# A change to a kernel

A Trainium2 kernel in raw Bass for eight cores. Each change is traced through the code before it is run; then its result is given, and at the end why.

## The inputs

From the reference program:

~~~python
kernel_name = 'mk_recurrent_d1_jaxref_r8_49a0fe'
_drawn_inputs = setup_inputs
def setup_inputs(seed: int=0):
    np.random.seed(seed)
    _w = jnp.asarray
    def _L0_attn_setup():
        import jax, jax.numpy as jnp
        import numpy as np
        EMBED = 128
        HEADS = 16
        SPARSITY = 4
        B, S = (2, 256)
        def _mask(seq_len):
            i = jnp.arange(seq_len)[:, None]
            j = jnp.arange(seq_len)[None, :]
            upper = j > i
            return upper | upper & ((j - i) % SPARSITY != 0)
        key = jax.random.key(seed)
        k0, k1, k2, k3, k4 = jax.random.split(key, 5)
        E = EMBED
        x = jax.random.normal(k0, (B, S, E), jnp.float32)
        in_proj_w = jax.random.normal(k1, (3 * E, E), jnp.float32) * E ** (-0.5)
        in_proj_b = jax.random.normal(k2, (3 * E,), jnp.float32) * 0.02
        out_proj_w = jax.random.normal(k3, (E, E), jnp.float32) * E ** (-0.5)
        out_proj_b = jax.random.normal(k4, (E,), jnp.float32) * 0.02
        return {'x': x, 'in_proj_w': in_proj_w, 'in_proj_b': in_proj_b, 'out_proj_w': out_proj_w, 'out_proj_b': out_proj_b}
    _L0_attn_in = _L0_attn_setup()
    def _L0_ffn_setup():
        import jax, jax.numpy as jnp
        import numpy as np
        from jax import lax
        B, L, D, E, K, DFF = (4, 256, 128, 8, 2, 256)
        key = jax.random.key(seed)
        k1, k2, k3, k4, k5 = jax.random.split(key, 5)
        s = 0.02
        return {'x': jax.random.normal(k1, (B, L, D), dtype=jnp.float32), 'Wr': jax.random.normal(k2, (D, E), dtype=jnp.float32) * s, 'Wg': jax.random.normal(k3, (E, D, DFF), dtype=jnp.float32) * s, 'Wu': jax.random.normal(k4, (E, D, DFF), dtype=jnp.float32) * s, 'Wd': jax.random.normal(k5, (E, DFF, D), dtype=jnp.float32) * s}
    _L0_ffn_in = _L0_ffn_setup()
    _d = {'L0_attn_x': _L0_attn_in['x'], 'L0_attn_in_proj_w': _L0_attn_in['in_proj_w'], 'L0_attn_in_proj_b': _L0_attn_in['in_proj_b'], 'L0_attn_out_proj_w': _L0_attn_in['out_proj_w'], 'L0_attn_out_proj_b': _L0_attn_in['out_proj_b'], 'L0_ffn_Wr': _L0_ffn_in['Wr'], 'L0_ffn_Wg': _L0_ffn_in['Wg'], 'L0_ffn_Wu': _L0_ffn_in['Wu'], 'L0_ffn_Wd': _L0_ffn_in['Wd']}
    _x0 = _d['L0_attn_x']
    _d['L0_attn_x'] = jax.random.normal(jax.random.fold_in(jax.random.key(seed), 1), (2, 1024, 128), dtype=_x0.dtype)
    del _x0
    return _d
def setup_inputs(seed=0):
    import zlib
    import numpy as np
    out = dict(_drawn_inputs(seed))
    spreads = {}
    factors = {'L0_attn_in_proj_w': 8.0,
     'L0_attn_in_proj_b': 8.0,
     'L0_attn_out_proj_w': 8.0,
     'L0_attn_out_proj_b': 182.482,
     'L0_ffn_Wr': 8.0,
     'L0_ffn_Wg': 8.0,
     'L0_ffn_Wu': 8.0,
     'L0_ffn_Wd': 8.0}
    for name, (base, spread) in spreads.items():
        noise = np.random.default_rng([zlib.crc32(name.encode()), seed]).standard_normal(out[name].shape)
        drawn = base * np.exp(spread * noise) if base else spread * noise
        out[name] = jnp.asarray(drawn.astype(out[name].dtype))
    for name, factor in factors.items():
        out[name] = (out[name] * factor).astype(out[name].dtype)
    return out
~~~

## The kernel

This version passes the check below. Parts that the changes do not touch are left out, as marked.

~~~python
from contextlib import ExitStack
import concourse.bass as bass
from concourse import mybir
F32 = mybir.dt.float32
BF16 = mybir.dt.bfloat16
ALU = mybir.AluOpType
ACT = mybir.ActivationFunctionType
X = mybir.AxisListType.X
P = 128
CORES = 8
B, S, E = 2, 1024, 128
H, D = 16, 8
SHARE = CORES // B
OWN = P // SHARE
BLOCKS = S // P
TOK = BLOCKS * OWN
TILES = TOK // P
G = 4
GROUPS = H // G
CH = 512
EXPERTS, DFF = 8, 256
FC = DFF // P
STEPS = EXPERTS * FC
PARTS = 3
SLOTS = 8
ONES_SLOT = 6
HALF = SLOTS * D
PAIRS = H // 2
# ... lines 29 to 44 stand in the diff
WARMING = 72
GATES = 4
WARM_AT_END = 9
PROBS = 4
A_UNITS = [[(1, 0, 512, True, 0)], [(2, 0, 512, False, 0)], [(3, 0, 512, False, 0)],
# ... lines 50 to 52 left out
B_UNITS = [[0], [1], [2], [3, 6, 7], [4, 5]]
NA, NB = len(A_UNITS), len(B_UNITS)
def width(kb):
    return TOK - kb * OWN
def columns(unit):
    at, found = 0, {}
    for kb in unit:
        found[kb] = at
        at += 2 * width(kb)
    return found, at
B_AT = [columns(unit)[0] for unit in B_UNITS]
B_COLS = [columns(unit)[1] for unit in B_UNITS]
def spaced(first, last, count):
    return [first + (last - first) * i / max(count - 1, 1) for i in range(count)]
EARLY = 6
# ... lines 68 to 88 stand in the diff
        for n, at in enumerate(times):
            timed.append((at, (kind, n)))
            later = LAG.get(kind, ())
            timed += [(at + lag, (other, n)) for other, lag in zip(later[::2], later[1::2])]
    for g in range(GROUPS):
        timed.append((AT["pv"][(g + 1) * NB - 1] + 0.2, ("raw", g)))
# ... lines 95 to 97 left out
UPS_LAST = ORDER.index(("up", STEPS - 1))
PAIR_OF = {}
for n, what in enumerate(UNITS):
    free = FIRST_PAIRS if ORDER.index(what) < UPS_LAST + 4 else FIRST_PAIRS + (GU_PAIR,)
# ... lines 102 to 108 stand in the diff
            return ctx.enter_context(nc.sbuf_tensor(name, shape, dt))
        def sem(name):
            return ctx.enter_context(nc.semaphore(name))
        ps = ctx.enter_context(nc.psum_tensor("ps", [P, 8, CH], F32))
        x_sb = sb("x_sb", [P, BLOCKS, E])
        xn = sb("xn", [P, BLOCKS, E])
# ... lines 115 to 122 stand in the diff
        w_d = sb("w_d", [P, EXPERTS, FC, E])
        ident = sb("ident", [P, P])
        ident_h = sb("ident_h", [P, P], BF16)
        rank = sb("rank", [P, EXPERTS])
        pick = sb("pick", [PARTS * EXPERTS, EXPERTS], BF16)
        masks_h = sb("masks_h", [P, 2 * P], BF16)
        bn = sb("bn", [P, BLOCKS, 6])
        mv = sb("mv", [P, BLOCKS, 2])
        stat = sb("stat", [P, 6, BLOCKS])
        warm = sb("warm", [P, 4])
        k_rest = sb("k_rest", [P, S])
        q_rest = sb("q_rest", [P, TOK])
        terms = sb("terms", [P, SLOTS, S + TOK], BF16)
        k_terms, q_terms = terms[:, :, 0:S], terms[:, :, S:]
        rows = sb("rows", [P, PAIRS, S + TOK], BF16)
        v_all = sb("v_all", [P, BLOCKS, H, VW])
        mx = sb("mx", [P, 2, 2, 2, 4])
        top = sb("top", [P, 2, 4, 2])
# ... lines 141 to 147 stand in the diff
        rt = sb("rt", [P, 8, TILES, EXPERTS])
        rs = sb("rs", [P, 8, TILES])
        combine = sb("combine", [P, TILES, EXPERTS])
        combine_parts = sb("combine_parts", [P, TILES, TERM], BF16)
        combine_t = sb("combine_t", [TERM, TOK], BF16)
        wide_combine = sb("wide_combine", [P, EXPERTS, TOK])
        gate = sb("gate", [P, GATES, TOK])
        up_sb = sb("up_sb", [P, GATES, TOK])
        hid = sb("hid", [P, EXPERTS, FC, TOK])
        z_t = sb("z_t", [P, TOK])
        silu_e = sb("silu_e", [P, TOK])
# ... lines 159 to 168 stand in the diff
        ident_ready = sem("ident_ready")
        terms_set = sem("terms_set")
        own_ready = sem("own_ready")
        pool_step = sem("pool_step")
        parts_set = sem("parts_set")
        masks_ready = sem("masks_ready")
        pick_ready = sem("pick_ready")
# ... lines 176 to 182 stand in the diff
        xnt_ready = [sem(f"xnt_ready{i}") for i in range(2)]
        k_done = sem("k_done")
        q_done = sem("q_done")
# ... lines 186 to 203 left out
        combine_t_ready = sem("combine_t_ready")
# ... lines 205 to 209 left out
        qk_loaded = [sem(f"qk_loaded{g}") for g in range(1, GROUPS)]
        a_scored = sem("a_scored")
        turned = sem("turned")
# ... lines 213 to 220 left out
        raw_copied = sem("raw_copied")
# ... lines 222 to 226 left out
        up_copied = sem("up_copied")
        hid_ready = sem("hid_ready")
        scaled = sem("scaled")
# ... lines 230 to 237 stand in the diff
        own_t = xn_t[:, :].rearrange("p (k s) -> p k s", s=P)[:, :, 0:OWN]
        def unit_used(what):
            return (a_used if what[0] == "a" else exp_done, what[1] + 1)
        def turn_bank_wait(engine, what):
            n = TURN_USES.index(what)
# ... lines 243 to 246 left out
            read = {"down": sum_done, "turn_max": maxima_placed, "turn_raw": normalised,
                    "combine": combine_t_ready, "wide": wide_copied}[kind]
# ... lines 249 to 251 left out
        turn_bank = ps[:, TURN_BANK, 0:TOK]
        max_turned = turn_bank.bitcast(BF16)
        raw_turned = turn_bank.rearrange("p (t h s) -> p t h s", t=TILES, s=SLOT)
        combine_bank = ps[0:TERM, TURN_BANK, 0:TOK // 2].bitcast(BF16)
        @block.sync
        def _(sp):
# ... lines 258 to 263 stand in the diff
                sp.dma_start(w_d[:, i * 4:(i + 1) * 4, :, :], w_down[i]).then_inc(down_loaded[i], 16)
            def spread(pair, columns, loaded):
                dims = slice(pair * 2 * D, (pair + 1) * 2 * D)
                sp.dma_start(rows[:, pair, columns], terms[dims, :, columns]).then_inc(loaded, 16)
            sp.wait_ge(terms_set, 1)
            sp.wait_ge(k_low, 1)
            sp.wait_ge(k_again, 1)
            sp.wait_ge(k_copied, 1)
            for pair in range(G // 2):
                spread(pair, slice(0, CH), k0_loaded)
            sp.wait_ge(q_low, 1)
            for pair in range(G // 2):
                spread(pair, slice(S, S + TOK), q_loaded)
            sp.wait_ge(k_low, 2)
            sp.wait_ge(k_again, 2)
            sp.wait_ge(k_copied, 2)
            for pair in range(G // 2):
                spread(pair, slice(CH, S), k1_loaded)
            for g in range(1, GROUPS):
                for pair in range(g * G // 2, (g + 1) * G // 2):
                    spread(pair, slice(0, S + TOK), qk_loaded[g - 1])
                if g < 3:
# ... lines 286 to 292 stand in the diff
        def _(pool):
            nc.gpsimd.memset(ident_h[:, :], 0.0)
            nc.gpsimd.memset(ident[:, :], 0.0).then_inc(pool_step, 1)
            pool.wait_ge(pool_step, 1)
            for m in (ident_h, ident):
# ... lines 298 to 302 left out
            ones = [ident_h[0:PARTS * EXPERTS, m * EXPERTS:(m + 1) * EXPERTS] for m in range(PARTS)]
            nc.gpsimd.tensor_tensor(pick[:, :], ones[0], ones[1], ALU.add).then_inc(pick_ready, 1)
            pool.wait_ge(pick_ready, 1)
            nc.gpsimd.tensor_tensor(pick[:, :], pick[:, :], ones[2], ALU.add).then_inc(pick_ready, 1)
            nc.gpsimd.memset(k_terms[:, ONES_SLOT, :], -1.0)
# ... lines 308 to 314 stand in the diff
                pool.wait_ge(k_high, c + 1)
                nc.gpsimd.tensor_copy(k_terms[:, 3:6:2, at], k_terms[:, 0, at].unsqueeze(1).to_broadcast([P, 2, CH]))\
                  .then_inc(k_copied, 1)
            for what in ORDER:
                if what[0] == "hid":
                    s = what[1]
                    pool.wait_ge(up_copied, s + 1)
                    nc.gpsimd.tensor_tensor(hid[:, s // FC, s % FC, :], gate[:, s % GATES, :], up_sb[:, s % GATES, :],
                                            ALU.mult).then_inc(hid_ready, 1)
                elif what[0] == "scale":
                    e = what[1]
                    pool.wait_ge(hid_ready, (e + 1) * FC)
                    pool.wait_ge(wide_copied, e // 2 + 1)
# ... lines 328 to 349 stand in the diff
                nc.scalar.activation(k_terms[:, 0, chunk(c)], ps[:, K_BANKS[c], :], ACT.Identity, bias=b_qk[:, 1:2])\
                  .then_inc(k_high, 1)
            def mid_k(c):
                act.wait_ge(k_cut, c + 1)
                nc.scalar.activation(k_terms[:, 1, chunk(c)], k_rest[:, chunk(c)], ACT.Copy).then_inc(k_mid, 1)
            high_k(0)
            act.wait_ge(q_done, 1)
            nc.scalar.activation(q_terms[:, 0:3, :], ps[:, Q_BANK, 0:TOK].unsqueeze(1).to_broadcast([P, 3, TOK]),
                                 ACT.Identity, bias=b_qk[:, 0:1]).then_inc(q_high, 1)
# ... lines 359 to 361 left out
            nc.scalar.activation(q_terms[:, 3:5, :], q_rest[:, :].unsqueeze(1).to_broadcast([P, 2, TOK]), ACT.Copy).then_inc(q_mid, 1)
            mid_k(1)
            act.wait_ge(logits_cut, 1)
            nc.scalar.activation(rt[:, 1, :, :], rt[:, 0, :, :], ACT.Exp).then_inc(router_exp, 1)
            for what in ORDER:
                if what[0] == "combine":
                    act.wait_ge(combine_turned, 1)
                    nc.scalar.activation(combine_t[:, :], combine_bank, ACT.Copy).then_inc(combine_t_ready, 1)
                elif what[0] == "wide":
                    j = what[1]
                    act.wait_ge(wide_done, j + 1)
                    nc.scalar.activation(wide_combine[:, 2 * j:2 * j + 2, :],
                                         ps[:, TURN_BANK, :].rearrange("p (e s) -> p e s", e=2), ACT.Copy)\
                      .then_inc(wide_copied, 1)
                elif what[0] == "relu":
# ... lines 377 to 380 left out
                    nc.scalar.activation(gate[:, s % GATES, :], ps[:, UP_BANKS[s], 0:TOK], ACT.Relu)
                    nc.scalar.activation(up_sb[:, s % GATES, :], ps[:, UP_BANKS[s], TOK:2 * TOK], ACT.Copy)\
                      .then_inc(up_copied, 1)
                elif what[0] == "exp":
                    n, u, pair = what[1], what[1] % NB, PAIR_OF["b", what[1]]
                    act.wait_ge(b_scored, n + 1)
                    if n >= PROBS:
                        act.wait_ge(pv_done, n - PROBS + 1)
                    nc.scalar.activation(probs[:, n % PROBS, :, 0:B_COLS[u]], ps[:, pair:pair + 2, 0:B_COLS[u]], ACT.Exp,
                                         scale=SCALE).then_inc(exp_done, 1)
# ... lines 391 to 399 stand in the diff
            for t in range(TILES):
                act.wait_ge(context_turned, t + 1)
                nc.scalar.activation(context_t[:, t * P:(t + 1) * P], ps[:, CONTEXT_BANKS[t], 0:P], ACT.Copy)\
                  .then_inc(context_t_ready, 1)
        @block.vector
        def _(dve):
            steps = [0]
            def link(ins):
                steps[0] += 1
                ins.then_inc(dve_step, 1)
                dve.wait_ge(dve_step, steps[0])
            nc.vector.memset(warm[:, 3:4], EPS)
            nc.vector.memset(warm[:, 0:1], 1.0).then_inc(warm_ready, 1)
            for e in range(EXPERTS):
                nc.vector.memset(rank[:, e:e + 1], float(EXPERTS - e))
            nc.vector.memset(v_all[:, :, :, D:VW], 1.0)
            link(nc.vector.memset(mx[:, :, :, :, :], 4 * MASKED))
            for i in range(2):
                dve.wait_ge(x_loaded[i], 16)
                for k in range(i * HB, (i + 1) * HB):
                    last = nc.vector.bn_stats(bn[:, k, :], x_sb[:, k, :])
            link(last)
# ... lines 422 to 429 stand in the diff
                                                op0=ALU.mult, op1=ALU.mult))
            link(nc.vector.scalar_tensor_tensor(out=stat[:, 0, :], in0=stat[:, 5, :], scalar=1.5, in1=stat[:, 3, :],
# ... lines 432 to 445 stand in the diff
                nc.vector.scalar_tensor_tensor(out=k_rest[:, at], in0=ps[:, K_BANKS[c], :], scalar=b_qk[:, 1:2],
                                               in1=k_terms[:, 0, at], op0=ALU.add, op1=ALU.subtract).then_inc(k_cut, 1)
            def low(c):
                at = slice(c * CH, (c + 1) * CH)
                dve.wait_ge(k_mid, c + 1)
                nc.vector.tensor_tensor(k_terms[:, 2, at], k_rest[:, at], k_terms[:, 1, at], ALU.subtract)\
                  .then_inc(k_low, 1)
            def again(c):
                at = slice(c * CH, (c + 1) * CH)
                nc.vector.tensor_copy(k_terms[:, 4, at], k_terms[:, 1, at]).then_inc(k_again, 1)
            def wide(a):
                return a.unsqueeze(2).to_broadcast([P, TILES, EXPERTS])
            def router():
                rank_w = rank[:, :].unsqueeze(1).to_broadcast([P, TILES, EXPERTS])
# ... lines 460 to 466 left out
                lg = ps[:, TURN_BANK, 0:TILES * EXPERTS].rearrange("p (t e) -> p t e", e=EXPERTS)
# ... lines 468 to 470 left out
                nc.vector.tensor_tensor(rt[:, 0, :, :], lg, wide(rs[:, 0, :]), ALU.subtract).then_inc(logits_cut, 1)
# ... lines 472 to 491 left out
                then(nc.vector.scalar_tensor_tensor(out=rt[:, 5, :, :], in0=rt[:, 4, :, :], scalar=-2.0, in1=p,
                                                    op0=ALU.mult, op1=ALU.add))
# ... lines 494 to 499 left out
                nc.vector.tensor_tensor(rt[:, 7, :, :], rt[:, 4, :, :], rt[:, 6, :, :], ALU.add)
                then(nc.vector.tensor_tensor(rs[:, 5, :], rs[:, 1, :], rs[:, 3, :], ALU.add))
                yield
                before()
                nc.vector.reciprocal(rs[:, 6, :], rs[:, 5, :])
                then(nc.vector.tensor_tensor(rt[:, 2, :, :], rt[:, 7, :, :], p, ALU.mult))
# ... lines 506 to 508 left out
                nc.vector.tensor_tensor(combine[:, :, :], rt[:, 2, :, :], wide(rs[:, 6, :]), ALU.mult)
                then(nc.vector.tensor_tensor(combine_part(0), rt[:, 2, :, :], wide(rs[:, 6, :]), ALU.mult))
                yield
                before()
                nc.vector.tensor_tensor(rt[:, 3, :, :], combine[:, :, :], combine_part(0), ALU.subtract)
                then(nc.vector.tensor_tensor(combine_part(1), combine[:, :, :], combine_part(0), ALU.subtract))
                yield
                before()
                nc.vector.tensor_tensor(combine_part(2), rt[:, 3, :, :], combine_part(1), ALU.subtract)\
# ... lines 518 to 524 stand in the diff
            nc.vector.scalar_tensor_tensor(out=q_rest[:, :], in0=ps[:, Q_BANK, 0:TOK], scalar=b_qk[:, 0:1],
                                           in1=q_terms[:, 0, :], op0=ALU.add, op1=ALU.subtract).then_inc(q_cut, 1)
            low(0)
            again(0)
            cut(1)
            dve.wait_ge(q_mid, 1)
            nc.vector.tensor_tensor(q_terms[:, 5, :], q_rest[:, :], q_terms[:, 3, :], ALU.subtract).then_inc(q_low, 1)
# ... lines 532 to 536 left out
            def values(i):
                dve.wait_ge(v_done, i + 1)
                nc.vector.tensor_tensor(
                    v_all[:, i * HB:(i + 1) * HB, :, 0:D],
                    ps[:, V_BANKS[i], :].rearrange("p (k h d) -> p k h d", k=HB, d=D),
                    b_v.unsqueeze(1).to_broadcast([P, HB, E]).rearrange("p k (h d) -> p k h d", d=D), ALU.add)\
# ... lines 543 to 545 left out
            def split_max(g):
# ... lines 547 to 550 left out
                link(nc.vector.tensor_tensor(part(i, 0), first, second, ALU.max))
                nc.vector.tensor_tensor(m_rest[:, i, :, :], top[:, i, :, :], part(i, 0), ALU.subtract)
                link(nc.vector.tensor_tensor(part(i, 1), top[:, i, :, :], part(i, 0), ALU.subtract))
                nc.vector.tensor_tensor(part(i, 2), m_rest[:, i, :, :], part(i, 1), ALU.subtract).then_inc(m_split, 1)
            for what in ORDER:
                if what[0] == "top":
                    for _ in range(ROUTES):
                        next(routing, None)
                if what[0] == "values":
                    values(what[1])
                    for _ in range(VALUE_ROUTES):
                        next(routing)
                elif what[0] == "top":
                    g, i = what[1] // NA, what[1] % NA
                    pair, buf = PAIR_OF["a", what[1]], g % 2
                    dve.wait_ge(a_scored, what[1] + 1)
                    if A_PLACES[i] is None:
                        found = mx[:, buf, :, :, :].rearrange("p r f q -> p r (f q)")[:, :, 0:8:6]
                        scores = ps[:, pair:pair + 2, :].rearrange("p r (f s) -> p r f s", f=2)
                    else:
                        half, q = A_PLACES[i]
                        found, scores = mx[:, buf, :, half, q], ps[:, pair:pair + 2, :]
                    nc.vector.tensor_reduce(found, scores, X, ALU.max).then_inc(a_used, 1)
                    if i == NA - 1:
# ... lines 575 to 580 stand in the diff
                    dve.wait_ge(down_done, c + 1)
                    if c == 0:
                        nc.vector.tensor_copy(z_t[:, :], turn_bank).then_inc(sum_done, 1)
                    else:
                        dve.wait_ge(sum_done, c)
                        nc.vector.tensor_tensor(z_t[:, :], turn_bank, z_t[:, :], ALU.add).then_inc(sum_done, 1)
                elif what[0] == "place":
                    g = what[1]
                    dve.wait_ge(turned, TURNS.index(("turn_max", g)) + 1)
                    places = rows[:, g * G // 2:(g + 1) * G // 2, S:].rearrange("p c (q w) -> p c q w", w=OWN_PAIR)
                    nc.vector.tensor_tensor(places, places, max_turned.rearrange("p (q c w) -> p c q w", c=2, w=OWN_PAIR),
                                            ALU.add).then_inc(maxima_placed, 1)
                elif what[0] == "gate":
# ... lines 594 to 600 stand in the diff
                    nc.vector.reciprocal(inverse[:, g, :, :], raw_turned[:, :, :, D]).then_inc(inverted, 1)
                    dve.wait_ge(inverted, g + 1)
                    nc.vector.tensor_tensor(
                        context[:, :, g * G * D:(g + 1) * G * D].rearrange("p t (h d) -> p t h d", d=D),
# ... lines 605 to 618 stand in the diff
                for _ in range(count):
                    nc.tensor.matmul(ps[:, WARM_BANK, 0:P], ident_h[:, :], ident_h[:, :], start=True, stop=True)
            pe.wait_ge(ident_ready, 1)
# ... lines 622 to 638 stand in the diff
                                        w_router_sb, start=True, stop=True)
            last.then_inc(logits_done, 1)
            def project_values(i):
# ... lines 642 to 648 stand in the diff
                if s % (2 * FC) == 0:
                    pe.wait_ge(gu_loaded[e // 2], 16)
                before = [i for i in range(s) if UP_BANKS[i] == UP_BANKS[s]]
                if before:
                    pe.wait_ge(up_copied, before[-1] + 1)
                elif UP_BANKS[s] == Q_BANK:
                    pe.wait_ge(q_cut, 1)
                for i in range(2):
                    last = nc.tensor.matmul(ps[:, UP_BANKS[s], i * TOK:(i + 1) * TOK], w_gu[:, e, i, c * P:(c + 1) * P],
                                            own_t, start=True, stop=True)
                last.then_inc(gu_done, 1)
            def turn_combine(what):
                pe.wait_ge(combine_ready, 1)
                turn_bank_wait(pe, what)
                for t in range(TILES):
                    last = nc.tensor.transpose(combine_bank[:, t * P:(t + 1) * P], combine_parts[:, t, :], ident_h[:, :])
                last.then_inc(combine_turned, 1)
            def wide_combines(what):
# ... lines 667 to 672 stand in the diff
                    last = nc.tensor.matmul(ps[:, TURN_BANK, i * TOK:(i + 1) * TOK],
                                            pick[:, e:e + 1].to_broadcast([PARTS * EXPERTS, P]),
                                            combine_t[0:PARTS * EXPERTS, :], start=True, stop=True)
                last.then_inc(wide_done, 1)
            def down(what):
# ... lines 678 to 682 left out
                for e in experts:
                    for f in range(FC):
                        last = nc.tensor.matmul(turn_bank, w_d[:, e, f, :], hid[:, e, f, :],
                                                start=(e == experts[0] and f == 0), stop=(e == experts[-1] and f == FC - 1))
                last.then_inc(down_done, 1)
            def pair_wait(what):
                n = UNITS.index(what)
# ... lines 690 to 692 left out
                elif PAIR_OF[what] == K_BANKS[0]:
                    pe.wait_ge(k_cut, 2)
                elif PAIR_OF[what] == V_BANKS[0]:
                    pe.wait_ge(v_ready, 2)
                else:
                    pe.wait_ge(up_copied, STEPS)
            def score_a(what):
# ... lines 700 to 710 left out
                for q, k0, keys, diagonal, at in A_UNITS[i]:
                    for c, r in tiles:
                        own = slice(S + q * OWN_PAIR, S + (q + 1) * OWN_PAIR)
                        last = nc.tensor.matmul(ps[c * HALF:(c + 1) * HALF, PAIR_OF[what] + r, at:at + keys],
# ... lines 715 to 717 left out
                    if diagonal:
                        for c, r in tiles:
                            last = nc.tensor.matmul(ps[c * HALF:(c + 1) * HALF, PAIR_OF[what] + r, at + keys - 2 * P:at + keys],
                                                    ident_h[pair_rows(r), pair_rows(r)], masks_h[pair_rows(r), :],
                                                    start=False, stop=True)
                last.then_inc(a_scored, 1)
            def turn_max(what):
# ... lines 725 to 727 left out
                for q in range(4):
                    last = nc.tensor.transpose(max_turned[:, q * P:(q + 1) * P], m_parts[:, g % 2, q, :], ident_h[:, :])
                last.then_inc(turned, 1)
            def score_b(what):
# ... lines 732 to 736 left out
                for i, kb in enumerate(B_UNITS[u]):
                    w = width(kb)
                    for c in range(2):
                        at = B_AT[u][kb] + c * w
# ... lines 741 to 744 left out
                for kb in B_UNITS[u]:
                    w = width(kb)
                    for r in range(2):
                        at = B_AT[u][kb]
                        own = ps[:, pair + r, at:at + 2 * w].rearrange("p (c w) -> p c w", w=w)[:, :, 0:OWN]
                        one = ident_h[pair_rows(r), r * HALF:r * HALF + OWN].unsqueeze(1).to_broadcast([HALF, 2, OWN])
                        last = nc.tensor.matmul(own, masks_h[pair_rows(r), 0:P], one, start=False, stop=(kb == B_UNITS[u][-1]))
                last.then_inc(b_scored, 1)
            def weigh(what):
                n = what[1]
                g, u = n // NB, n % NB
                pe.wait_ge(exp_done, n + 1)
                if n == 0:
                    pe.wait_ge(v_ready, 2)
                    pe.wait_ge(up_copied, EARLY)
                if u == 0 and g:
                    pe.wait_ge(raw_copied, g)
                for kb in B_UNITS[u]:
                    w = width(kb)
                    for h in range(G):
                        at = B_AT[u][kb] + h // 2 * w
                        last = nc.tensor.matmul(ps[h * SLOT:h * SLOT + VW, PV_BANK, kb * OWN:TOK],
                                                v_all[:, kb, g * G + h, :], probs[:, n % PROBS, h % 2, at:at + w],
                                                start=(kb == 0), stop=(u == NB - 1 and kb == B_UNITS[u][-1]))
                last.then_inc(pv_done, 1)
            def turn_raw(what):
# ... lines 771 to 777 stand in the diff
                    score_a(what)
                elif what[0] == "turn_max":
                    turn_max(what)
                elif what[0] == "b":
                    score_b(what)
                elif what[0] == "pv":
                    weigh(what)
                elif what[0] == "turn_raw":
                    if what[1] == GROUPS - 1:
                        pe.wait_ge(pv_done, GROUPS * NB)
                        keep_warm(WARM_AT_END)
                    turn_raw(what)
                elif what[0] == "values":
                    project_values(what[1])
                elif what[0] == "up":
                    up(what[1])
                elif what[0] == "combine":
                    turn_combine(what)
                elif what[0] == "wide":
                    wide_combines(what)
                elif what[0] == "down":
                    down(what)
            keep_warm(WARM_AT_END)
# ... lines 801 to 807 stand in the diff
                nc.tensor.matmul(ps[:, OUT_BANKS[t], 0:P], w_out_sb, context_t[:, t * P:(t + 1) * P],
                                 start=True, stop=True).then_inc(out_projected, 1)
def kernel(L0_attn_x, L0_attn_in_proj_w, L0_attn_in_proj_b, L0_attn_out_proj_w, L0_attn_out_proj_b,
           L0_ffn_Wr, L0_ffn_Wg, L0_ffn_Wu, L0_ffn_Wd):
    import numpy as np
# ... lines 813 to 815 left out
    x = np.asarray(L0_attn_x)
    b_in = np.asarray(L0_attn_in_proj_b).reshape(3, E)
    gate_up = np.stack([np.asarray(L0_ffn_Wg), np.asarray(L0_ffn_Wu)], 1).reshape(EXPERTS // 2, 2, 2, P, DFF)
    down = np.asarray(L0_ffn_Wd).reshape(2, EXPERTS // 2, FC, P, E)
# ... lines 820 to 825 stand in the diff
        own = np.arange(OWN) * SHARE + j
        inside = np.concatenate([own, np.setdiff1d(np.arange(P), own)])
        tokens = (np.arange(BLOCKS)[:, None] * P + inside).reshape(-1)
# ... lines 829 to 842 stand in the diff
    build(nc, *args, out)
    r = run_bass_kernel_spmd(nc, in_maps, core_ids=list(range(CORES)))
    y = np.empty((B, S, E), np.float32)
    for core in range(CORES):
        y[core // SHARE, core % SHARE::SHARE] = r.results[core]["out"].T
    return y
~~~

## The check

Each version is built for the chip and then run in the instruction-level simulator with its race detector on. The run must end, and the outputs must be finite and agree with the reference within bounds. A version can fail by a data race, a semaphore race, a deadlock, NaN or inf, wrong values, a read of memory that it has not written, or a refusal by the build. The simulator fills memory that was never written with NaN and refuses most reads of bytes that still belong to an earlier tile. The race detector takes semaphore waits and drains, with what follows from them, as order. Queue order serves between TensorE's matmuls and transposes, except in the row-tile case below; on another engine it does not order a compute instruction's write after an earlier compute instruction's read, whatever the distance. It also counts as data races, when nothing orders them, two engines on one PSUM bank and 32-partition quadrant, reads included; two matmuls from different row tiles of one tiling mode into one bank and quadrant; and two Pool instructions in which different Q7 cores both read or both write the same 16 partitions, the cores being counted from each operand's start partition. A wait on an engine's compute instruction covers its earlier compute instructions. Most reads of SBUF or PSUM bytes last written under another tensor's name are refused, padding included.

## Change 1, to the kernel above

~~~diff
--- before.py
+++ after.py
@@ -29,16 +29,18 @@
 OWN_PAIR = 2 * OWN
 SLOT = P // G
 VW = D + 1
-FRONT = 4 * E + 2 * P + EXPERTS + 2
+FRONT = 2 * E + 2
+MORE = 2 * E + 2 * P + EXPERTS
 END = E + TOK + 1
 SCALE = float(D) ** -0.5
 EPS = 1e-5
 MASKED = -1e30
 FIRST_PAIRS, GU_PAIR = (2, 0), 4
 PV_BANK, TURN_BANK, WARM_BANK = 6, 7, 5
+XN_BANKS = (0, 1, 5, 6)
 K_BANKS, Q_BANK, V_BANKS = (2, 3), 4, (0, 1)
 CONTEXT_BANKS, OUT_BANKS = (0, 1), (2, 4)
-DVE_BLOCKS = 5
+ACT_BLOCKS = (3, 6, 7)
 CHUNK = 2
 CHUNKS = EXPERTS // CHUNK
 TERM = 32
@@ -68,21 +70,26 @@
 UP_BANKS = [(5, 6, 4)[s % 3] if s < EARLY else (5, 4)[s % 2] for s in range(STEPS)]
 ROUTES, VALUE_ROUTES = 2, 4
 AT = {
-    "values": [-4.0, -3.9],
-    "up": spaced(-2.9, -0.5, EARLY) + spaced(0.5, 9.0, STEPS - EARLY),
-    "a": [float(i) for i in range(GROUPS * NA)],
-    "turn_max": [g * NA + NA + 0.6 for g in range(GROUPS)],
-    "b": [g * NA + NA + 2.0 + i for g in range(GROUPS) for i in range(NB)],
-    "pv": [g * NA + NA + 3.4 + i for g in range(GROUPS) for i in range(NB)],
-    "turn_raw": [g * NA + NA + NB + 3.0 for g in range(GROUPS)],
-    "combine": [7.0],
-    "wide": spaced(8.0, 11.0, EXPERTS // 2),
-    "scale": spaced(12.0, 20.0, EXPERTS),
-    "down": [14.6, 17.2, 19.6, 22.4],
+    "values": [-21.74, -10.44],
+    "up": [-12.95, -8.69, -8.15, -6.35, -5.72, -5.16, -3.23, 0.84, 2.52, 2.82,
+           3.28, 6.37, 6.55, 7.05, 8.09, 9.40],
+    "a": [-2.15, 0.30, 2.60, 2.69, 2.95, 4.32, 5.51, 7.62, 8.64, 8.75,
+          10.04, 11.39, 13.00, 13.78, 14.17, 17.92, 17.96, 18.05, 18.47, 18.48],
+    "turn_max": [6.86, 10.36, 17.70, 20.35],
+    "b": [7.98, 8.18, 10.28, 10.28, 10.76, 11.24, 12.96, 14.70, 15.89, 17.04,
+          18.30, 18.82, 19.28, 19.85, 21.55, 22.31, 22.38, 24.27, 26.18, 26.42],
+    "pv": [8.40, 10.54, 12.30, 12.49, 13.40, 14.80, 14.95, 17.16, 17.83, 18.07,
+           21.11, 21.20, 21.32, 23.60, 24.07, 27.70, 28.20, 30.03, 32.51, 33.10],
+    "turn_raw": [14.97, 27.17, 38.30, 54.66],
+    "combine": [3.66],
+    "wide": [6.19, 7.71, 8.56, 12.24],
+    "scale": [2.68, 4.76, 16.36, 17.18, 19.63, 23.25, 26.57, 29.31],
+    "down": [9.49, 18.20, 18.68, 23.52],
 }
-LAG = {"up": ("relu", 0.1, "hid", 0.8), "b": ("exp", 0.1), "turn_max": ("place", 0.4), "turn_raw": ("context", 0.4),
-       "down": ("sum", 0.6), "a": ("top", 0.3)}
-GATE_AT = 24.0
+LAG = {"up": ("relu", 0.61, "hid", 1.79), "b": ("exp", 0.01),
+       "turn_max": ("place", 0.01), "turn_raw": ("context", 1.18),
+       "down": ("sum", 0.21), "a": ("top", 0.01)}
+GATE_AT = 24.03
 def schedule():
     timed = [(GATE_AT, ("gate", 0))]
     for kind, times in AT.items():
@@ -102,7 +109,7 @@
     PAIR_OF[what] = min(free, key=lambda pair: max([i for i in range(n) if PAIR_OF[UNITS[i]] == pair], default=-1))
 TURNS = [w for w in ORDER if w[0] in ("turn_max", "turn_raw")]
 TURN_USES = [w for w in ORDER if w[0] in ("turn_max", "turn_raw", "combine", "wide", "down")]
-def build(nc, x, front, w_gate_up, w_down, end, out):
+def build(nc, x, front, more, w_gate_up, w_down, end, out):
     ctx = ExitStack()
     with ctx:
         def sb(name, shape, dt=F32):
@@ -115,8 +122,10 @@
         xn_t = sb("xn_t", [P, S])
         own_copy = sb("own_copy", [P, TOK])
         front_sb = sb("front_sb", [P, FRONT])
-        w_in_sb, b_v, masks_sb = front_sb[:, 0:3 * E], front_sb[:, 3 * E:4 * E], front_sb[:, 4 * E:4 * E + 2 * P]
-        w_router_sb, b_qk = front_sb[:, FRONT - EXPERTS - 2:FRONT - 2], front_sb[:, FRONT - 2:]
+        w_q, w_k, b_qk = front_sb[:, 0:E], front_sb[:, E:2 * E], front_sb[:, 2 * E:]
+        more_sb = sb("more_sb", [P, MORE])
+        w_v, b_v, masks_sb = more_sb[:, 0:E], more_sb[:, E:2 * E], more_sb[:, 2 * E:2 * E + 2 * P]
+        w_router_sb = more_sb[:, 2 * E + 2 * P:]
         end_sb = sb("end_sb", [P, END])
         w_out_sb, x_own_t, b_o = end_sb[:, 0:E], end_sb[:, E:E + TOK], end_sb[:, E + TOK:]
         w_gu = sb("w_gu", [P, EXPERTS, 2, DFF])
@@ -141,7 +150,7 @@
         m_rest = sb("m_rest", [P, 2, 4, 2])
         m_parts = sb("m_parts", [P, 2, 4, P], BF16)
         probs = sb("probs", [P, PROBS, 2, CH])
-        raw = sb("raw", [P, TOK])
+        raw = sb("raw", [P, 2, TOK])
         inverse = sb("inverse", [P, GROUPS, TILES, G])
         context = sb("context", [P, TILES, E])
         context_t = sb("context_t", [P, TOK])
@@ -159,10 +168,12 @@
         silu_d = sb("silu_d", [P, TOK])
         silu_r = sb("silu_r", [P, TOK])
         g_t = sb("g_t", [P, TOK])
+        x_bias = sb("x_bias", [P, TOK])
         gated = sb("gated", [P, TOK])
         o_t = sb("o_t", [P, TOK])
         x_loaded = [sem(f"x_loaded{i}") for i in range(2)]
         front_loaded = sem("front_loaded")
+        more_loaded = sem("more_loaded")
         end_loaded = sem("end_loaded")
         gu_loaded = [sem(f"gu_loaded{i}") for i in range(EXPERTS // 2)]
         down_loaded = [sem(f"down_loaded{i}") for i in range(2)]
@@ -176,7 +187,7 @@
         warm_ready = sem("warm_ready")
         dve_step = sem("dve_step")
         var_ready = sem("var_ready")
-        sd_ready = sem("sd_ready")
+        root_ready = sem("root_ready")
         scale_ready = sem("scale_ready")
         xn_ready = [sem(f"xn_ready{i}") for i in range(2)]
         xn_turned = sem("xn_turned")
@@ -230,8 +241,8 @@
         down_done = sem("down_done")
         sum_done = sem("sum_done")
         ez_done = sem("ez_done")
-        g_ready = sem("g_ready")
-        o_ready = sem("o_ready")
+        gated_ready = sem("gated_ready")
+        o_ready = [sem(f"o_ready{t}") for t in range(TILES)]
         stored = sem("stored")
         block = ctx.enter_context(nc.Block())
         HB = BLOCKS // 2
@@ -258,6 +269,7 @@
             for i in range(2):
                 sp.dma_start(x_sb[:, i * HB:(i + 1) * HB, :], x[i]).then_inc(x_loaded[i], 16)
             sp.dma_start(front_sb[:, :], front).then_inc(front_loaded, 16)
+            sp.dma_start(more_sb[:, :], more).then_inc(more_loaded, 16)
             for i in range(EXPERTS // 2):
                 sp.dma_start(w_gu[:, 2 * i:2 * i + 2, :, :], w_gate_up[i]).then_inc(gu_loaded[i], 16)
             def load_down(i):
@@ -286,7 +298,7 @@
                     load_down(g - 1)
             sp.dma_start(end_sb[:, :], end).then_inc(end_loaded, 16)
             for t in range(TILES):
-                sp.wait_ge(o_ready, t + 1)
+                sp.wait_ge(o_ready[t], 1)
                 sp.dma_start(out[:, t * P:(t + 1) * P], o_t[:, t * P:(t + 1) * P]).then_inc(stored, 16)
             sp.wait_ge(stored, 16 * TILES)
         @block.gpsimd
@@ -308,7 +320,7 @@
             rest = terms[:, :, :].rearrange("p t c -> p (t c)")[:, ONES_SLOT * (S + TOK) + S:]
             nc.gpsimd.memset(rest.bitcast(F32), 0.0).then_inc(terms_set, 1)
             for i in range(2):
-                pool.wait_ge(xnt_ready[i], 1)
+                pool.wait_ge(xnt_ready[i], 2)
             nc.gpsimd.tensor_copy(own_copy[:, :].rearrange("p (k u) -> p k u", u=OWN), own_t).then_inc(own_ready, 1)
             for c in range(2):
                 at = slice(c * CH, (c + 1) * CH)
@@ -328,22 +340,26 @@
                     nc.gpsimd.tensor_tensor(hid[:, e, :, :], hid[:, e, :, :],
                                             wide_combine[:, e, :].unsqueeze(1).to_broadcast([P, FC, TOK]), ALU.mult)\
                       .then_inc(scaled, 1)
+            pool.wait_ge(gated_ready, 1)
+            nc.gpsimd.tensor_tensor(o_t[:, 0:P], gated[:, 0:P], x_bias[:, 0:P], ALU.add).then_inc(o_ready[0], 1)
         @block.scalar
         def _(act):
             def chunk(c):
                 return slice(c * CH, (c + 1) * CH)
+            nc.scalar.preload_act_table_set("natural_log_exp_and_others")
             act.wait_ge(warm_ready, 1)
-            nc.scalar.activation(warm[:, 1:2], warm[:, 0:1], ACT.Sqrt)
+            nc.scalar.activation(warm[:, 1:2], warm[:, 0:1], ACT.Ln)
             act.wait_ge(var_ready, 1)
-            nc.scalar.activation(stat[:, 2, :], mv[:, :, 1], ACT.Sqrt, bias=warm[:, 3:4]).then_inc(sd_ready, 1)
+            nc.scalar.activation(stat[:, 2, :], mv[:, :, 1], ACT.Ln, bias=warm[:, 3:4]).then_inc(root_ready, 1)
+            act.wait_ge(root_ready, 1)
+            nc.scalar.activation(stat[:, 3, :], stat[:, 2, :], ACT.Exp, scale=-0.5).then_inc(root_ready, 1)
             act.wait_ge(scale_ready, 1)
-            for k in range(DVE_BLOCKS, BLOCKS):
-                last = nc.scalar.activation(xn[:, k, :], x_sb[:, k, :], ACT.Identity, scale=stat[:, 0, k:k + 1],
-                                            bias=stat[:, 1, k:k + 1])
-            last.then_inc(xn_ready[1], 1)
-            act.wait_ge(xn_turned, 1)
-            nc.scalar.activation(xn_t[:, chunk(0)], ps[:, 0, :], ACT.Copy).then_inc(xnt_ready[0], 1)
-            nc.scalar.activation(warm[:, 2:3], warm[:, 0:1], ACT.Exp)
+            for k in ACT_BLOCKS:
+                nc.scalar.activation(xn[:, k, :], x_sb[:, k, :], ACT.Identity, scale=stat[:, 0, k:k + 1],
+                                     bias=stat[:, 1, k:k + 1]).then_inc(xn_ready[k // HB], 1)
+            for i in range(2):
+                act.wait_ge(xn_turned, i + 1)
+                nc.scalar.activation(xn_t[:, i * CH:i * CH + CH // 2], ps[:, XN_BANKS[2 * i], 0:CH // 2], ACT.Copy).then_inc(xnt_ready[i], 1)
             act.wait_ge(front_loaded, 16)
             def high_k(c):
                 act.wait_ge(k_done, c + 1)
@@ -391,9 +407,9 @@
                 elif what[0] == "raw":
                     g = what[1]
                     act.wait_ge(pv_done, (g + 1) * NB)
-                    if g:
-                        act.wait_ge(turned, TURNS.index(("turn_raw", g - 1)) + 1)
-                    nc.scalar.activation(raw[:, :], ps[:, PV_BANK, 0:TOK], ACT.Copy).then_inc(raw_copied, 1)
+                    if g > 1:
+                        act.wait_ge(turned, TURNS.index(("turn_raw", g - 2)) + 1)
+                    nc.scalar.activation(raw[:, g % 2, :], ps[:, PV_BANK, 0:TOK], ACT.Copy).then_inc(raw_copied, 1)
                 elif what[0] == "gate":
                     act.wait_ge(sum_done, CHUNKS)
                     nc.scalar.activation(silu_e[:, :], z_t[:, :], ACT.Exp, scale=-1.0).then_inc(ez_done, 1)
@@ -422,8 +438,7 @@
             for k in range(BLOCKS):
                 last = nc.vector.bn_aggr(mv[:, k, :], bn[:, k, :])
             last.then_inc(var_ready, 1)
-            dve.wait_ge(sd_ready, 1)
-            link(nc.vector.reciprocal(stat[:, 3, :], stat[:, 2, :]))
+            dve.wait_ge(root_ready, 2)
             link(nc.vector.scalar_tensor_tensor(out=stat[:, 4, :], in0=mv[:, :, 1], scalar=EPS, in1=stat[:, 3, :],
                                                 op0=ALU.add, op1=ALU.mult))
             link(nc.vector.scalar_tensor_tensor(out=stat[:, 5, :], in0=stat[:, 4, :], scalar=-0.5, in1=stat[:, 3, :],
@@ -432,14 +447,13 @@
                                                 op0=ALU.add, op1=ALU.mult))
             nc.vector.scalar_tensor_tensor(out=stat[:, 1, :], in0=mv[:, :, 0], scalar=-1.0, in1=stat[:, 0, :],
                                            op0=ALU.mult, op1=ALU.mult).then_inc(scale_ready, 1)
-            for k in range(DVE_BLOCKS):
-                last = nc.vector.tensor_scalar(xn[:, k, :], x_sb[:, k, :], mv[:, k, 0:1], stat[:, 0, k:k + 1],
-                                               ALU.subtract, ALU.mult)
-                if k == HB - 1:
-                    last.then_inc(xn_ready[0], 1)
-            last.then_inc(xn_ready[1], 1)
-            dve.wait_ge(xn_turned, 2)
-            nc.vector.tensor_copy(xn_t[:, CH:2 * CH], ps[:, 1, :]).then_inc(xnt_ready[1], 1)
+            for k in range(BLOCKS):
+                if k not in ACT_BLOCKS:
+                    nc.vector.tensor_scalar(xn[:, k, :], x_sb[:, k, :], mv[:, k, 0:1], stat[:, 0, k:k + 1],
+                                            ALU.subtract, ALU.mult).then_inc(xn_ready[k // HB], 1)
+            for i in range(2):
+                dve.wait_ge(xn_turned, i + 1)
+                nc.vector.tensor_copy(xn_t[:, i * CH + CH // 2:(i + 1) * CH], ps[:, XN_BANKS[2 * i + 1], 0:CH // 2]).then_inc(xnt_ready[i], 1)
             def cut(c):
                 at = slice(c * CH, (c + 1) * CH)
                 dve.wait_ge(k_high, c + 1)
@@ -518,7 +532,7 @@
                   .then_inc(combine_ready, 1)
             def combine_part(m):
                 return combine_parts[:, :, m * EXPERTS:(m + 1) * EXPERTS]
-            dve.wait_ge(front_loaded, 16)
+            dve.wait_ge(more_loaded, 16)
             nc.vector.tensor_copy(masks_h[:, :], masks_sb).then_inc(masks_ready, 1)
             cut(0)
             dve.wait_ge(q_high, 1)
@@ -575,6 +589,8 @@
                         dve.wait_ge(a_used, (g + 1) * NA)
                         if g == 0:
                             dve.wait_ge(parts_set, 1)
+                        elif g > 1:
+                            dve.wait_ge(turned, TURNS.index(("turn_max", g - 2)) + 1)
                         split_max(g)
                 elif what[0] == "sum":
                     c = what[1]
@@ -594,7 +610,10 @@
                     dve.wait_ge(ez_done, 1)
                     link(nc.vector.tensor_scalar(silu_d[:, :], silu_e[:, :], 1.0, None, ALU.add))
                     link(nc.vector.reciprocal(silu_r[:, :], silu_d[:, :]))
-                    nc.vector.tensor_tensor(g_t[:, :], z_t[:, :], silu_r[:, :], ALU.mult).then_inc(g_ready, 1)
+                    link(nc.vector.tensor_tensor(g_t[:, :], z_t[:, :], silu_r[:, :], ALU.mult))
+                    dve.wait_ge(end_loaded, 16)
+                    link(nc.vector.scalar_tensor_tensor(out=x_bias[:, :], in0=g_t[:, :], scalar=b_o, in1=x_own_t,
+                                                        op0=ALU.mult, op1=ALU.add))
                 elif what[0] == "context":
                     g = what[1]
                     dve.wait_ge(turned, TURNS.index(("turn_raw", g)) + 1)
@@ -605,14 +624,12 @@
                         raw_turned[:, :, :, 0:D],
                         inverse[:, g, :, :].unsqueeze(3).to_broadcast([P, TILES, G, D]), ALU.mult)\
                       .then_inc(normalised, 1)
-            dve.wait_ge(g_ready, 1)
-            dve.wait_ge(end_loaded, 16)
             for t in range(TILES):
                 dve.wait_ge(out_projected, t + 1)
                 at = slice(t * P, (t + 1) * P)
-                link(nc.vector.scalar_tensor_tensor(out=gated[:, at], in0=ps[:, OUT_BANKS[t], 0:P], scalar=b_o,
-                                                    in1=g_t[:, at], op0=ALU.add, op1=ALU.mult))
-                nc.vector.tensor_tensor(o_t[:, at], gated[:, at], x_own_t[:, at], ALU.add).then_inc(o_ready, 1)
+                nc.vector.tensor_tensor(gated[:, at], ps[:, OUT_BANKS[t], 0:P], g_t[:, at], ALU.mult).then_inc(gated_ready, 1)
+            dve.wait_ge(gated_ready, TILES)
+            nc.vector.tensor_tensor(o_t[:, P:TOK], gated[:, P:TOK], x_bias[:, P:TOK], ALU.add).then_inc(o_ready[1], 1)
         @block.tensor
         def _(pe):
             def keep_warm(count):
@@ -622,17 +639,19 @@
             keep_warm(WARMING)
             pe.wait_ge(ident_ready, 2)
             for i in range(2):
-                pe.wait_ge(xn_ready[i], 1 + i)
+                pe.wait_ge(xn_ready[i], HB)
                 for k in range(HB):
-                    last = nc.tensor.transpose(ps[:, i, k * P:(k + 1) * P], xn[:, i * HB + k, :], ident[:, :])
+                    last = nc.tensor.transpose(ps[:, XN_BANKS[2 * i + k // 2], k % 2 * P:(k % 2 + 1) * P], xn[:, i * HB + k, :],
+                                               ident[:, :])
                 last.then_inc(xn_turned, 1)
             pe.wait_ge(front_loaded, 16)
             for c in range(2):
-                pe.wait_ge(xnt_ready[c], 1)
+                pe.wait_ge(xnt_ready[c], 2)
                 if c == 1:
-                    nc.tensor.matmul(ps[:, Q_BANK, 0:TOK], w_in_sb[:, 0:E], own_t, start=True, stop=True).then_inc(q_done, 1)
-                nc.tensor.matmul(ps[:, K_BANKS[c], :], w_in_sb[:, E:2 * E], xn_t[:, c * CH:(c + 1) * CH],
+                    nc.tensor.matmul(ps[:, Q_BANK, 0:TOK], w_q, own_t, start=True, stop=True).then_inc(q_done, 1)
+                nc.tensor.matmul(ps[:, K_BANKS[c], :], w_k, xn_t[:, c * CH:(c + 1) * CH],
                                  start=True, stop=True).then_inc(k_done, 1)
+            pe.wait_ge(more_loaded, 16)
             pe.wait_ge(own_ready, 1)
             for t in range(TILES):
                 last = nc.tensor.matmul(ps[:, TURN_BANK, t * EXPERTS:(t + 1) * EXPERTS], own_copy[:, t * P:(t + 1) * P],
@@ -642,7 +661,7 @@
                 for k in range(HB):
                     at = (i * HB + k) * P
                     last = nc.tensor.matmul(ps[:, V_BANKS[i], k * E:(k + 1) * E], xn_t[:, at:at + P],
-                                            w_in_sb[:, 2 * E:3 * E], start=True, stop=True)
+                                            w_v, start=True, stop=True)
                 last.then_inc(v_done, 1)
             def up(s):
                 e, c = s // FC, s % FC
@@ -667,6 +686,7 @@
                 j = what[1]
                 if j == 0:
                     pe.wait_ge(pick_ready, 2)
+                    pe.wait_ge(combine_t_ready, 1)
                 turn_bank_wait(pe, what)
                 for i in range(2):
                     e = 2 * j + i
@@ -771,7 +791,7 @@
                 pe.wait_ge(raw_copied, what[1] + 1)
                 turn_bank_wait(pe, what)
                 for t in range(TILES):
-                    last = nc.tensor.transpose(turn_bank[:, t * P:(t + 1) * P], raw[:, t * P:(t + 1) * P], ident[:, :])
+                    last = nc.tensor.transpose(turn_bank[:, t * P:(t + 1) * P], raw[:, what[1] % 2, t * P:(t + 1) * P], ident[:, :])
                 last.then_inc(turned, 1)
             for what in ORDER:
                 if what[0] == "a":
@@ -801,7 +821,6 @@
             pe.wait_ge(normalised, GROUPS)
             for t in range(TILES):
                 nc.tensor.transpose(ps[:, CONTEXT_BANKS[t], 0:P], context[:, t, :], ident[:, :]).then_inc(context_turned, 1)
-            keep_warm(WARM_AT_END)
             pe.wait_ge(end_loaded, 16)
             for t in range(TILES):
                 pe.wait_ge(context_t_ready, t + 1)
@@ -820,6 +839,7 @@
     w_gate_up = np.ascontiguousarray(gate_up.transpose(0, 3, 1, 2, 4))
     w_down = np.ascontiguousarray(down.transpose(0, 3, 1, 2, 4))
     w_in_t = np.asarray(L0_attn_in_proj_w).T
+    front = np.concatenate([w_in_t[:, 0:2 * E], b_in[:2].T], 1)
     in_maps = []
     for core in range(CORES):
         batch, j = core // SHARE, core % SHARE
@@ -829,14 +849,14 @@
         hidden = np.where(inside[None, :] > own[:, None], np.float32(MASKED), np.float32(0.0))
         before, after = np.zeros_like(hidden), np.full_like(hidden, MASKED)
         masks = np.tile(np.block([[hidden, after], [before, hidden]]), (2, 1))
-        front = np.concatenate([w_in_t, np.tile(b_in[2], (P, 1)), masks, np.asarray(L0_ffn_Wr), b_in[:2].T], 1)
+        more = np.concatenate([w_in_t[:, 2 * E:], np.tile(b_in[2], (P, 1)), masks, np.asarray(L0_ffn_Wr)], 1)
         end = np.concatenate([np.asarray(L0_attn_out_proj_w).T, x[batch][j::SHARE].T,
                               np.asarray(L0_attn_out_proj_b).reshape(E, 1)], 1)
         in_maps.append({"x": np.ascontiguousarray(x[batch][tokens].reshape(2, BLOCKS // 2, P, E).transpose(0, 2, 1, 3)),
-                        "front": np.ascontiguousarray(front), "w_gate_up": w_gate_up, "w_down": w_down,
+                        "front": np.ascontiguousarray(front), "more": np.ascontiguousarray(more), "w_gate_up": w_gate_up, "w_down": w_down,
                         "end": np.ascontiguousarray(end)})
     nc = bacc.Bacc("TRN2", target_bir_lowering=False, num_devices=CORES)
-    names = ("x", "front", "w_gate_up", "w_down", "end")
+    names = ("x", "front", "more", "w_gate_up", "w_down", "end")
     args = [nc.dram_tensor(n, in_maps[0][n].shape, mb.dt.from_np(in_maps[0][n].dtype), kind="ExternalInput").ap()
             for n in names]
     out = nc.dram_tensor("out", (E, TOK), mb.dt.float32, kind="ExternalOutput").ap()
~~~

### Trace

1. The diff, in order.
 - Constants: FRONT = 258, MORE = 520, `XN_BANKS = (0, 1, 5, 6)`, and `ACT_BLOCKS = (3, 6, 7)` in place of DVE_BLOCKS.
 - AT, LAG and GATE_AT: every queue order is new.
 - `build` takes `more`. `front_sb` is split into `front_sb` and `more_sb`. `raw` gains two buffers. New: `x_bias`, `more_loaded`, `root_ready`, `gated_ready` and an `o_ready` list.
 - SP loads `more` and waits `o_ready[t]`.
 - Pool waits `xnt_ready[i]` at 2 and does the first final add.
 - ACT preloads a table set, computes Ln then Exp, normalises blocks 3, 6 and 7, copies half of each xn_t chunk, and double-buffers `raw`.
 - DVE loses the reciprocal, normalises the other blocks, copies the other halves, waits `more_loaded`, gains a wait before `split_max`, and forms `x_bias` in gate and `gated` in the tail.
 - PE uses the new transpose banks, new weight names, a `combine_t_ready` wait and `raw[:, g % 2]`, and drops one `keep_warm`.
 - The host packs `front` and `more`.

2. Packing. `front` is 256 + 2 = 258 columns, with b_qk at 256:258. `more` is 128 + 128 + 256 + 8 = 520, in the order v weights, b_v, masks, router. The slices match. The names tuple and the `build` parameters both run x, front, more, w_gate_up, w_down, end.

3. Does DVE still see b_qk loaded after `front_loaded` became `more_loaded`? `cut(0)` first waits `k_high` 1. ACT's `high_k` follows `act.wait_ge(front_loaded, 16)`, so the order is transitive. The q_rest subtraction waits `q_high`, from the same ACT queue. On PE, w_q and w_k follow `front_loaded`, while the router and value weights follow `more_loaded`. DVE reads masks and b_v after its own `more_loaded` wait.

4. Statistics. ACT: stat2 = Ln(var + EPS), `root_ready` 1, wait 1, stat3 = Exp(-0.5 * stat2), `root_ready` 2. DVE waits 2. The unchanged Newton step then gives stat0 = (1.5 - 0.5(v + eps)r²)r, an inverse square root. EPS in `warm[:, 3:4]` precedes the `warm_ready` instruction on DVE. The Trainium skill on ScalarE activation LUTs places exp and ln together in `natural_log_exp_and_others`, with copy, identity and relu in every set.

5. Counts for xn. First half: DVE 0, 1, 2 and ACT 3 make 4. Second half: DVE 4, 5 and ACT 6, 7 make 4. PE waits HB = 4, reachable only with all increments. Each `xnt_ready[i]` receives one from ACT and one from DVE, and every waiter takes 2.

6. Transpose banks. i = 0 fills banks 0 and 1, i = 1 fills 5 and 6, each with two 128-column blocks. ACT reads 0 and 5; DVE reads 1 and 6. While they read 0 and 1, PE writes 5 and 6, so no pair shares a bank. Warming in bank 5 is earlier on PE itself. Could values or up overwrite a bank being read? PE has waited both `xnt_ready` semaphores at 2 before reaching ORDER, which closes it.

7. First ORDER entries that PE acts on: values 0 (-21.74), up 0 (-12.95), values 1 (-10.44), up 1 (-8.69). Up 0 and 1 take banks 5 and 6, closed above. Up 2 takes bank 4 and waits `q_cut`. Up 3 (-6.35, bank 5) waits relu 0 (-12.34). Up 15 (9.40) waits relu 13 (7.66). All waits look backwards.

8. Pool meets scale 0 at 2.68, which waits `wide_copied` 1, made at 6.19. Is there a cycle? Hids 0 to 7 precede it (hid 7 is at 2.63). Before wide 0, ACT runs relu 8, 9 and 10; the last reuses the slot of hid 6, already done. Relu 11 (6.98) comes after wide 0. PE's ups before 6.19 need only earlier relus. No cycle. The slot waits themselves are in omitted lines.

9. Combine moved to 3.66. Before it DVE has 8 value route steps and five tops with two each, 18 steps. If the router needed more, DVE's next top would wait `a_scored` 6 while PE sits in combine. The deciding middle of the router is left out; the printed line spans suggest about fifteen steps.

10. Combine now precedes turn_max 0. Are `combine_parts` padding columns 24 to 31 ordered? Their writer is not printed. A Pool memset among Pool's early lines would be covered by PE's `own_ready` wait before the router matmuls.

11. Turn bank order: combine, wide 0, turn_max 0, wide 1, wide 2, down 0, turn_max 1, wide 3, turn_raw 0, turn_max 2, down 1, down 2, turn_max 3, down 3, turn_raw 1 to 3. Each reader precedes the next user: place 6.87 before 7.71, sum 9.70 before 10.36, context 16.15 before 17.70, sum 23.73 before 27.17, context 39.48 before 54.66. Wide 0 also waits `combine_t_ready`. Down 2 (18.68) needs scales up to 23.25, but Pool depends only on hids and wides already issued.

12. Scores and probabilities. Group 2's b begins at 18.30, after place 17.71; group 3's at 22.31, after 20.36. Exp 19 (26.43) waits pv 15, issued at 27.70. Between them on PE stands turn_raw 1, needing raw 1 (18.27) and sum 3; pv 15 needs exp 15 and raw 2 (24.27). None lies behind exp 19, so PE reaches pv 15. Unit a10 (10.04) is the fourth entry or later after up 15 and may take pair 4; it waits `up_copied` 16, made by relu 15 at 10.01.

13. Reused buffers. Raw 2 waits turn_raw 0, and raw 3 waits turn_raw 1 (27.17, before 33.30). PE reads the same index g % 2. `split_max` 2 and 3 wait turn_max 0 and 1, so `m_parts` is not overwritten while being transposed.

14. Tail. x_bias = g * b_o + x and gated = attention * g; their sum is the old (attention + b_o) * g + x. `end_loaded` is now waited in gate, and the printed SP load depends on nothing from gate. The g_t and x_bias writes are linked. Pool waits `gated_ready` 1, covering `gated[:, 0:P]` and x_bias. DVE waits 2 and writes the other half of o_t. Pool's operands are SBUF only, and the product has one PSUM input. Each o_t half has its own ready semaphore, `o_ready[t]`.

15. No fault stands on the printed lines. The riskiest new placement is the early combine: its padding would be ordered by `pe.wait_ge(own_ready, 1)`, and its router count seems to fit 18 steps. Residual doubt lies in that hidden count, the other omitted waits and the builder's handling of the table preload. The forecast is a pass.

Verdict before the run: it passes the check (chance of passing: 84 in 100).

### Result

The version passed the check. It also gave the right result on a Trainium2 chip.

## Why change 1 passed

A near version failed with a data race:

~~~text
PsumBankConflict: PSUM bank conflict (core 0): Activation READ(ps) and the earlier DVE READ(ps) both use PSUM bank 0, partitions 0-31, and nothing orders them: the earlier instruction is DVE instruction #38 and engine Activation is only synchronized with DVE instructions through #35.
Prior Instruction I-390 : DVE TensorCopy wait:S[xn_turned]>=1 out=[dt.float32@xn_t_set+256:[[1024, 128], [1, 256]]] in=[dt.float32@ps_set+256:[[4096, 128], [1, 256]]]  update:S[xnt_ready0]++1
[cut]
~~~

From that version to this one (the hunks that bear on the fault; 5 others are left out):

~~~diff
--- before.py
+++ after.py
@@ -38,4 +38,5 @@
 FIRST_PAIRS, GU_PAIR = (2, 0), 4
 PV_BANK, TURN_BANK, WARM_BANK = 6, 7, 5
+XN_BANKS = (0, 1, 5, 6)
 K_BANKS, Q_BANK, V_BANKS = (2, 3), 4, (0, 1)
 CONTEXT_BANKS, OUT_BANKS = (0, 1), (2, 4)
@@ -347,5 +360,5 @@
             for i in range(2):
                 act.wait_ge(xn_turned, i + 1)
-                nc.scalar.activation(xn_t[:, i * CH:i * CH + CH // 2], ps[:, i, 0:CH // 2], ACT.Copy).then_inc(xnt_ready[i], 1)
+                nc.scalar.activation(xn_t[:, i * CH:i * CH + CH // 2], ps[:, XN_BANKS[2 * i], 0:CH // 2], ACT.Copy).then_inc(xnt_ready[i], 1)
             act.wait_ge(front_loaded, 16)
             def high_k(c):
@@ -440,5 +454,5 @@
             for i in range(2):
                 dve.wait_ge(xn_turned, i + 1)
-                nc.vector.tensor_copy(xn_t[:, i * CH + CH // 2:(i + 1) * CH], ps[:, i, CH // 2:CH]).then_inc(xnt_ready[i], 1)
+                nc.vector.tensor_copy(xn_t[:, i * CH + CH // 2:(i + 1) * CH], ps[:, XN_BANKS[2 * i + 1], 0:CH // 2]).then_inc(xnt_ready[i], 1)
             def cut(c):
                 at = slice(c * CH, (c + 1) * CH)
@@ -628,5 +642,6 @@
                 pe.wait_ge(xn_ready[i], HB)
                 for k in range(HB):
-                    last = nc.tensor.transpose(ps[:, i, k * P:(k + 1) * P], xn[:, i * HB + k, :], ident[:, :])
+                    last = nc.tensor.transpose(ps[:, XN_BANKS[2 * i + k // 2], k % 2 * P:(k % 2 + 1) * P], xn[:, i * HB + k, :],
+                                               ident[:, :])
                 last.then_inc(xn_turned, 1)
             pe.wait_ge(front_loaded, 16)
~~~

The easiest place to break was the shared evacuation of the transposed input. ACT and DVE both wait on the same `xn_turned` count and are then free to run together, and nothing orders one after the other. The new PE line writes `XN_BANKS[2 * i + k // 2]`, so half 0 fills banks 0 and 1, and half 1 fills banks 5 and 6. ACT reads `XN_BANKS[2 * i]` (0, then 5). DVE reads `XN_BANKS[2 * i + 1]` (1, then 6). The two never read one bank.

The near version kept each half in bank `i`: ACT read `ps[:, i, 0:CH // 2]` and DVE read `ps[:, i, CH // 2:CH]`. The message names that pair: the DVE TensorCopy from `ps_set+256` after `xn_turned>=1`, then an Activation read of bank 0, partitions 0-31. The columns are disjoint, but the bank is the same. The deciding rule is in the Trainium skill's PSUM page: two engines on one bank and quadrant collide, reads included. The kernel before the change was protected because ACT copied all of bank 0 and DVE all of bank 1.

Reuse is closed too: PE waits `xnt_ready[c]` at 2 for both halves before values or up write those banks.

The trace in hindsight. Step 6 decided it and reached the real risk: it recounted the four banks and their readers. Step 9 is false in "18 steps": two `next(routing)` calls precede ORDER, the two value entries give 8, and the sixth top runs its two `next(routing, None)` calls before it waits `a_scored` 6, so six tops add 12, making 22. Step 15 repeats "18 steps". Steps 9 and 10 also rested on left-out lines: the router's length, guessed at "about fifteen steps", and the writer of the `combine_parts` padding. Step 8 left the gate slot waits to omitted lines. The pass settles for this version that the router finishes in time, that the padding read is accepted and that the table preload builds. The chip run gave the right result.

To carry over. When a PSUM evacuation is split between ACT and DVE behind one semaphore count, list the bank each engine reads on every trip: disjoint columns of one bank still collide, even when both only read.
